# A change to a kernel

A Trainium2 kernel in raw Bass. Each change is traced through the code before it is run; then its result is given, and at the end why.

## The inputs

From the reference program:

~~~python
kernel_name = 'mk_flamingo_gated_d2_seqx_r4_da77c8'
~~~

The reference program's inputs, by name, type and shape:

~~~text
x: float32 [4, 512, 512]
fside_BxS2xS2_0: float32 [4, 512, 512]
ctx_1024: float32 [4, 512, 256]
fside_BxSx2_0: float32 [4, 512, 2]
g_xattn: float32 [2]
g_ffn: float32 [2]
L0_ffn_gate_w: float32 [8, 512]
L0_ffn_gate_b: float32 [8]
L0_ffn_W1: float32 [8, 256, 512]
L0_ffn_W2: float32 [8, 512, 256]
L0_ffn_W3: float32 [8, 256, 512]
L0_ffn_Ws1: float32 [256, 512]
L0_ffn_Ws2: float32 [512, 256]
L0_ffn_Ws3: float32 [256, 512]
L1_xattn_Wq: float32 [512, 512]
L1_xattn_Wkv: float32 [256, 1024]
L1_xattn_Wout: float32 [512, 512]
L1_xattn_bout: float32 [512]
L1_ffn_router_w: float32 [8, 512]
L1_ffn_w1: float32 [8, 512, 128]
L1_ffn_w2: float32 [8, 128, 512]
L1_ffn_w3: float32 [8, 512, 128]
~~~

## The kernel

This version passes the check below. Parts that the changes do not touch are left out, as marked.

~~~python
import math
from contextlib import ExitStack, contextmanager
import numpy as np
import concourse.bass as bass
from concourse import mybir
P = 128
F32 = mybir.dt.float32
BF16 = mybir.dt.bfloat16
F16 = mybir.dt.float16
I32 = mybir.dt.int32
U32 = mybir.dt.uint32
ALU = mybir.AluOpType
# ... lines 13 to 17 left out
ROUNDER = 12582912.0
# ... lines 19 to 22 left out
    def __init__(self, eng, sem, base=0):
        self.eng, self.sem, self.base, self.n = eng, sem, base, 0
    def step(self, ins):
        ins.then_inc(self.sem, 1)
        self.n += 1
    def wait(self):
        self.eng.wait_ge(self.sem, self.base + self.n)
# ... lines 30 to 32 left out
    def sem(name):
        held.append(nc.alloc_semaphore(f"{prefix}{name}"))
        return held[-1]
# ... lines 36 to 49 left out
def flamingo_gated_stack(nc, x, fside_sq, ctx, fside_pos, g_xattn, g_ffn, gate_w, gate_b, W1, W2, W3,
                         Ws1, Ws2, Ws3, Wq, Wkv, Wout, bout, router_w, w1, w2, w3, out):
    NB, S, D = x.shape
    TB = S // P
    NT = NB * TB
    DC = D // P
    with ExitStack() as top:
        X = top.enter_context(nc.sbuf_tensor("X", [P, NT, D], F32))
        identf = top.enter_context(nc.sbuf_tensor("identf", [P, P], F32))
        identb = top.enter_context(nc.sbuf_tensor("identb", [P, P], BF16))
        tg = top.enter_context(nc.sbuf_tensor("tg", [P, 4], F32))
        ln_eps = top.enter_context(nc.sbuf_tensor("ln_eps", [P, 1], F32))
        PS = top.enter_context(nc.psum_tensor("PS", [P, 8, 512], F32))
        tables = nc.dram_tensor("rope_tables", (NB, P, 2, S), F32).ap()
        k_raw = nc.dram_tensor("k_raw", (NB * DC, P, S), F32).ap()
        k_parts = nc.dram_tensor("k_parts", (NB, 3, D, S), BF16).ap()
# ... lines 66 to 83 stand in the diff
    IC = I0 // P
    with ExitStack() as s:
        def sb(name, shape, dt=F32):
            return s.enter_context(nc.sbuf_tensor(name, shape, dt))
        sem = s.enter_context(signals(nc, "l0_"))
        class Linear:
            def __init__(self, n, k, xin, win):
# ... lines 91 to 95 left out
                self.root = sb(f"root{n}", [P, self.kc])
# ... lines 97 to 125 left out
        xh = sb("xh", [P, TB, D])
        guw = sb("guw", [P, 4, D])
        dw = sb("dw", [P, 4, I0])
        stats = sb("stats", [P, NB * TB, 6])
        mv = sb("mv", [P, NB * TB, 2])
        sd = sb("sd", [P, NB * TB])
        rstd = sb("rstd", [P, NB * TB])
# ... lines 133 to 140 left out
        up = Linear("_up", D, xh, guw)
# ... lines 142 to 146 left out
        side = SideJobs(nc, sb, sem, PS, identf, ctx, fside_pos, Wkv, tables_dram, k_raw, v_dram)
# ... lines 148 to 152 left out
        var_ready = sem("var_ready")
        sd_ready = sem("sd_ready")
        shift_ready = sem("shift_ready")
        hs_ready = sem("hs_ready")
        silu_ready = sem("silu_ready")
# ... lines 158 to 163 stand in the diff
        block = s.enter_context(nc.Block())
        @block.sync
        def _(sp):
# ... lines 167 to 170 left out
            sp.dma_start(gates[:, 0:2], g_xattn.partition_broadcast(P)).then_inc(gates_loaded, 16)
            sp.dma_start(gates[:, 2:4], g_ffn.partition_broadcast(P)).then_inc(gates_loaded, 16)
            sp.dma_start(X[:, TB:, :], x_v[:, TB:, :]).then_inc(x_loaded[1], 16)
            for i in range(NB + 1):
                side.sync_store(sp, i, 0)
                if i < NB - 1:
                    sp.wait_ge(up.scales_ready, i + 1)
                    sp.dma_start(guw[:], fside_v[i + 1]).then_inc(up.w_loaded, 16)
                if 1 <= i < NB:
# ... lines 180 to 186 stand in the diff
            pool.memset(identb[:], 0.0).then_inc(consts_ready, 1)
            pool.memset(ln_eps[:], LN_EPS).then_inc(consts_ready, 1)
            pool.wait_ge(consts_ready, 3)
            for m in (identf, identb):
                pool.affine_select(out=m[:], in_=m[:], compare_op=ALU.not_equal, fill=1.0, base=0,
                                   pattern=[[-1, P]], channel_multiplier=1).then_inc(consts_ready, 1)
            pool.memset(before[:], 1.0).then_inc(counting_ready, 1)
            pool.memset(ones_b[:], 1.0).then_inc(counting_ready, 1)
            pool.wait_ge(counting_ready, 2)
            pool.affine_select(out=before[:], in_=before[:], compare_op=ALU.is_gt, fill=0.0, base=0,
                               pattern=[[1, P]], channel_multiplier=-1).then_inc(counting_ready, 1)
            side.pool_start(pool)
            def add_batch(b):
                for t in range(TB):
                    pool.wait_ge(y_ready, b * TB + t + 1)
                    rows = X[:, b * TB + t, :]
                    nc.gpsimd.tensor_tensor(rows, y[:, t, :], rows, ALU.add).then_inc(x_updated, 1)
# ... lines 204 to 338 left out
        def _(act):
            def root(L, b):
                act.wait_ge(L.ratio_ready, b + 1)
                nc.scalar.activation(L.root[:], L.ratio[:], ACT.Sqrt).then_inc(L.root_ready, 1)
# ... lines 343 to 357 left out
            def take_up_w(u, half, bank):
                act.wait_ge(up.wqT_done, 2 * u + half + 1)
                nc.scalar.activation(up.wqT[:, 2 * half:2 * half + 2, :], PS[:, bank:bank + 2, :], ACT.Copy,
                                     bias=-ROUNDER).then_inc(up.wqT_ready, 1)
            def take_down_w(d):
                act.wait_ge(down.wqT_done, d + 1)
                nc.scalar.activation(down.wqT[:], PS[:, 4:6, :], ACT.Copy, bias=-ROUNDER).then_inc(down.wqT_ready, 1)
            def take_down_x(d):
                act.wait_ge(down.xqT_done, d + 1)
                nc.scalar.activation(down.xqT[:], PS[:, 4:7:2, :], ACT.Copy, bias=-ROUNDER).then_inc(down.xqT_ready, 1)
            def norm_root(b):
                tiles = slice(b * TB, (b + 1) * TB)
                act.wait_ge(var_ready, b + 1)
                nc.scalar.activation(sd[:, tiles], mv[:, tiles, 1], ACT.Sqrt, bias=ln_eps[:]).then_inc(sd_ready, 1)
# ... lines 372 to 376 left out
            def normalize(b):
                act.wait_ge(shift_ready, b)
                act.wait_ge(up.x_scaled, b)
                for t in range(b * TB, (b + 1) * TB):
                    last = nc.scalar.activation(xh[:, t % TB, :], X[:, t, :], ACT.Identity, bias=row_shift[:, t % TB:t % TB + 1],
                                                scale=rstd[:, t:t + 1])
                last.then_inc(up.x_ready, 1)
            def bring_root():
                nc.scalar.activation(spare_root[:], ln_eps[:], ACT.Sqrt)
            norm_root(0)
            side.scalar_start(act)
            for i in range(NB):
# ... lines 389 to 396 left out
                root(up, u)
# ... lines 398 to 402 left out
                if d >= 0:
                    root(down, d)
# ... lines 405 to 419 left out
                if u == 0:
                    act.wait_ge(gates_loaded, 32)
                    nc.scalar.activation(tg[:], gates[:], ACT.Tanh).then_inc(tg_ready, 1)
# ... lines 423 to 434 left out
            root(down, d)
# ... lines 436 to 438 left out
            shift_w(down, d)
            take_wsc_row(down, d, 4)
# ... lines 441 to 446 stand in the diff
            side.scalar(act, NB, 6)
        @block.vector
        def _(v):
            ch = Chain(v, steps)
            def row_stats(b):
                tiles = range(b * TB, (b + 1) * TB)
                for t in tiles:
                    ch.step(nc.vector.bn_stats(stats[:, t, :], X[:, t, :]))
                ch.wait()
                for t in tiles:
                    last = nc.vector.bn_aggr(mv[:, t, :], stats[:, t, :])
                last.then_inc(var_ready, 1)
            def row_scales(b):
                tiles = slice(b * TB, (b + 1) * TB)
                v.wait_ge(sd_ready, b + 1)
                ch.step(nc.vector.reciprocal(rstd[:, tiles], sd[:, tiles]))
                ch.wait()
            def row_shifts(b):
                row_scales(b)
                tiles = slice(b * TB, (b + 1) * TB)
                nc.vector.scalar_tensor_tensor(row_shift[:], mv[:, tiles, 0], -1.0, rstd[:, tiles], ALU.mult, ALU.mult).then_inc(shift_ready, 1)
            def normalize(b):
                row_scales(b)
                for t in range(b * TB, (b + 1) * TB):
                    last = nc.vector.tensor_scalar(xh[:, t % TB, :], X[:, t, :], mv[:, t, 0:1], rstd[:, t:t + 1],
                                                   ALU.subtract, ALU.mult)
# ... lines 473 to 481 left out
            def ratio(L, b):
# ... lines 483 to 485 left out
                ch.step(nc.vector.reciprocal(L.inv_w[:], L.amax[:, L.kc:]))
                ch.wait()
                nc.vector.tensor_tensor(L.ratio[:], L.amax[:, 0:L.kc], L.inv_w[:], ALU.mult).then_inc(L.ratio_ready, 1)
            def s_columns(L, b):
                v.wait_ge(L.root_ready, b + 1)
                ch.step(nc.vector.tensor_scalar(L.s_col[:], L.root[:], QUANT_EPS, None, ALU.max))
                ch.wait()
                nc.vector.reciprocal(L.rs_col[:], L.s_col[:]).then_inc(L.s_cols_ready, 1)
# ... lines 494 to 496 left out
            def w_scales(L, b):
# ... lines 498 to 502 left out
                nc.vector.reciprocal(L.inv_scale[:, 4:8], L.scale[:, 4:8]).then_inc(L.scales_ready, 1)
# ... lines 504 to 506 left out
            def x_scales(L, b):
# ... lines 508 to 512 left out
                nc.vector.reciprocal(L.inv_scale[:, 0:4], L.scale[:, 0:4]).then_inc(L.x_scaled, 1)
            def take_up_x(b):
                for half, bank in ((0, 2), (1, 0)):
                    v.wait_ge(up.xqT_done, 2 * b + half + 1)
                    nc.vector.tensor_scalar(up.xqT[:, 2 * half:2 * half + 2, :], PS[:, bank:bank + 2, :], ROUNDER, None,
                                            ALU.subtract).then_inc(up.xqT_ready, 1)
# ... lines 519 to 528 left out
            def gate_scale(b):
                ch.step(nc.vector.tensor_scalar(gated_scale[:], down.scale[:, 0:4], tg[:, 0:1], None, ALU.mult))
                ch.wait()
            def take_down(b, tiles):
                v.wait_ge(down.wsc_row_ready, b + 1)
                if b:
                    v.wait_ge(x_updated, b * TB)
# ... lines 536 to 539 left out
            def add_rows(b, t):
                v.wait_ge(y_ready, b * TB + t + 1)
                rows = X[:, b * TB + t, :]
                nc.vector.tensor_tensor(rows, y[:, t, :], rows, ALU.add).then_inc(x_updated, 1)
# ... lines 544 to 605 left out
            v.wait_ge(down.x_ready, NB * TB)
            scale_w(down, d, 6, 256)
            w_scales(down, d)
# ... lines 609 to 620 stand in the diff
        self.IC = inner // P
        self.NT = tokens // P
        self.tiles = 2 * self.NT + experts - 1
UNROLL = 4
FIRST = 2
class Weights:
    FILLS, RING = 6, 4
    def __init__(self, nc, sb, sem, PS, identf, W13, W2, shared13, shared2, W1_d, W2_d, W3_d, Ws1, Ws2, Ws3):
        self.nc, self.PS, self.identf, self.W13, self.W2 = nc, PS, identf, W13, W2
        self.shared13, self.shared2 = shared13, shared2
        self.E, self.I, self.D = W1_d.shape
# ... lines 632 to 638 left out
        self.sources = [(Ws1.rearrange(rows, p=P), Ws3.rearrange(rows, p=P), Ws2.rearrange(rows, p=P))]
# ... lines 640 to 663 left out
    def scalar(self, act, f):
# ... lines 665 to 667 left out
        else:
            out = self.W13[:, n - 1, part, :] if part < self.DC else self.W2[:, n - 1, part - self.DC, :]
        act.wait_ge(self.filled, f + 1)
        self.nc.scalar.copy(out, self.PS[:, f % self.RING, :]).then_inc(self.taken, 1)
def shared_weights(keep, inner, d):
# ... lines 673 to 679 stand in the diff
    assert NB == 4
    TURNS = (2, 0, 3, 1)
    BUFFER = (0, 1, 0, 0)
    LATE = (2, 3)
    NS = moe.NT // 2
    with ExitStack() as s:
# ... lines 686 to 705 stand in the diff
        rwT_ready = sem("rwT_ready")
        pick_ready = sem("pick_ready")
        var_ready = sem("var_ready")
        sd_ready = sem("sd_ready")
        xh_ready = sem("xh_ready")
        x_turned = sem("x_turned")
        xT_ready = sem("xT_ready")
        xT_stored = sem("xT_stored")
        lT_done = sem("lT_done")
# ... lines 715 to 721 stand in the diff
        router = Router(nc, sb, sem, PS[:, 4, :], moe, before, ones_b, logits, gate_b_row, True, weights, pos,
                        tile_set, token_of, xh[:].rearrange("p t d -> p (t d)").bitcast(F16))
        shared13, shared2 = shared_weights(shared_w, I, D)
        turned = Weights(nc, sb, sem, PS, identf, W13, W2, shared13, shared2, *raw)
# ... lines 726 to 738 left out
        def front(first_set, turn, logit, up, down, set_of, choose, count, place):
# ... lines 740 to 769 left out
            rows(3, (2, 3), last_logits, nothing)
            hidden(4, 1, 0, nothing, count)
            hidden(5, 1, 1, nothing, nothing)
# ... lines 773 to 784 stand in the diff
        @block.vector
        def _(v):
            ch = Chain(v, steps)
            def norm(n):
                b = TURNS[n]
                for t in range(TB):
                    ch.step(nc.vector.bn_stats(stats[:, t, :], X[:, b * TB + t, :]))
                ch.wait()
# ... lines 793 to 804 stand in the diff
                last.then_inc(xh_ready, 1)
            def add(j):
                v.wait_ge(z_ready, j + 1)
                nc.vector.tensor_tensor(X[:, j, :], X[:, j, :], Z[j % ZR][:], ALU.add).then_inc(added, 1)
            for c in range(DC):
                if c == 0:
                    last = nc.vector.tensor_copy(pick[:], identf[:, 0:E])
                else:
# ... lines 813 to 827 stand in the diff
            router.vector_end(v)
        @block.scalar
        def _(act):
            act.wait_ge(rw_turned, 1)
# ... lines 832 to 845 stand in the diff
                        act.wait_ge(lT_done, (1, 3)[n - 2])
                        act.wait_ge(xT_stored, 16 * (n - 1))
                    nc.scalar.copy(xT[BUFFER[n]][:, c, :], PS[:, c, :]).then_inc(xT_ready, 1)
                if n < NB - 1:
                    root(n + 1)
                if TURNS[n] in LATE:
                    act.wait_ge(xT_ready, (n + 1) * DC)
                    act.dma_start(xT_late[TURNS[n] - LATE[0]], xT[BUFFER[n]][:]).then_inc(xT_stored, 16)
# ... lines 854 to 856 left out
                nc.scalar.copy(lT[:], PS[:, 4, :]).then_inc(lT_ready, 1)
            def logit(n):
                b = TURNS[n]
# ... lines 860 to 862 left out
            def take_z(j):
# ... lines 864 to 866 left out
                nc.scalar.activation(Z[j % ZR][:], PS[:, 7, :], ACT.Copy, scale=tgate).then_inc(z_ready, 1)
# ... lines 868 to 875 left out
            front(first_set, turn, logit, take_hidden, take_z, lambda f: turned.scalar(act, f),
                  lambda: router.scalar(act, True), lambda: None, lambda: router.scalar_place(act))
# ... lines 878 to 885 stand in the diff
                    pool.wait_ge(down_done, b * TB)
                nc.gpsimd.tensor_tensor(HT[:, i, :], SG[:], UP[:], ALU.mult).then_inc(HT_ready, 1)
# ... lines 888 to 892 left out
            store(2)
            gate(0, 1)
# ... lines 895 to 901 stand in the diff
                pool.tensor_copy(idx[:, k:k + 1], token_of[:, k:k + 1]).then_inc(first_idx_ready, 1)
                pool.wait_ge(first_idx_ready, k + 1)
                pool.nop(nofuse=True)
                pool.indirect_dma_start(out=rows[k][:], out_offset=None, in_=xn_dram,
                                        in_offset=bass.IndirectOffsetOnAxis(ap=idx[:, k:k + 1].bitcast(U32), axis=0)).then_inc(first_gathered, 16)
# ... lines 907 to 913 stand in the diff
            pe.wait_ge(rwT_ready, 1)
            def first_set():
# ... lines 916 to 928 stand in the diff
                for c in range(DC):
                    pe.wait_ge(xT_ready, n * DC + c + 1)
                    last = nc.tensor.matmul(PS[32 * c:32 * c + 32, 4, :], rwT[:, c, :], xT[BUFFER[n]][:, c, :], start=True, stop=True)
                last.then_inc(lT_done, 1)
            def logit(n):
                pe.wait_ge(lT_ready, n + 1)
                pe.wait_ge(pick_ready, DC)
                for t in range(TB):
                    last = nc.tensor.matmul(PS[:, 4, t * E:(t + 1) * E], lT[:, t * P:(t + 1) * P], pick[:], start=True, stop=True)
# ... lines 938 to 957 left out
class Router:
    def __init__(self, nc, sb, sem, bank, moe, before, ones_b, logits, gate_b_row, softmax_first, weights, pos,
                 tile_set, token_of, onehot):
        self.nc, self.bank, self.moe, self.before, self.ones_b, self.logits = nc, bank, moe, before, ones_b, logits
        self.gate_b_row, self.softmax_first, self.weights, self.pos = gate_b_row, softmax_first, weights, pos
        self.tile_set, self.token_of = tile_set, token_of
        E, NT, R = moe.E, moe.NT, moe.tiles
# ... lines 965 to 1021 left out
        last = [(k, t) for k in range(2) for t in range(self.moe.NT)][-1]
# ... lines 1023 to 1027 left out
    def scalar_place(self, act):
        act.wait_ge(self.placed, 1)
        self.nc.scalar.copy(self.token_of[:], self.bank[:, 0:self.moe.tiles]).then_inc(self.token_of_ready, 1)
# ... lines 1031 to 1038 left out
    def tensor(self, pe):
# ... lines 1040 to 1043 left out
        self.nc.tensor.matmul(self.bank[:, n:2 * n], self.ones_b[:], m, start=True, stop=True).then_inc(self.ranks_done, 1)
    def vector(self, v, meanwhile):
        nc, E, NT, R = self.nc, self.moe.E, self.moe.NT, self.moe.tiles
        ch = Chain(v, self.steps)
# ... lines 1048 to 1058 left out
        if self.softmax_first:
            do(nc.vector.tensor_reduce(self.top[:, 0, :], self.logits[:], AX.X, ALU.max))
            nc.vector.tensor_tensor(self.rank[:], self.logits[:], over_e(self.top[:, 0, :]), ALU.subtract).then_inc(self.shifted, 1)
# ... lines 1062 to 1080 left out
        else:
            v.wait_ge(self.mask_ready, 1)
            nc.vector.tensor_tensor(self.first[:], self.top[:, 1, :], self.top[:, 0, :], ALU.subtract).then_inc(self.shifted, 1)
# ... lines 1084 to 1120 left out
        nc.vector.tensor_copy(self.pos[:], self.posf[:]).then_inc(self.slots_ready, 1)
# ... lines 1122 to 1127 left out
class KeyRotation:
    LAG = 1
    STEPS = 7
    def __init__(self, nc, sb, sem, k_raw, tables_dram, k_parts):
        self.nc, self.k_raw, self.tables_dram, self.k_parts = nc, k_raw, tables_dram, k_parts
        self.NB, _, _, self.S = tables_dram.shape
# ... lines 1134 to 1136 left out
        self.raw = [sb(f"k_raw{k}", [P, 1, self.S]) for k in range(2)]
# ... lines 1138 to 1151 left out
    def sync_start(self, sp):
        sp.dma_start(self.tab[:], self.tables_dram.rearrange("b p k s -> p b k s")).then_inc(self.tab_loaded, 16)
    def sync(self, sp, group, turn):
# ... lines 1155 to 1157 left out
        if unit:
# ... lines 1159 to 1161 left out
            sp.dma_start(self.raw[k][:, 0, :], self.k_raw[bass.ds(m, 1)].rearrange("a p s -> p (a s)")).then_inc(self.raw_loaded[k], 16)
# ... lines 1163 to 1171 left out
    def vector(self, v, group, turn):
# ... lines 1173 to 1177 left out
        raw, swapped, parts = self.raw[k][:], self.swapped[:], self.parts[k]
        ch = Chain(v, self.steps, m * self.STEPS)
# ... lines 1180 to 1190 left out
        else:
# ... lines 1192 to 1201 left out
            nv.tensor_tensor(parts[:, 2:3, :], raw, parts[:, 1:2, :], ALU.subtract).then_inc(self.cut, 1)
def expert_tiles(nc, PS, ident, moe, W13, W2, tile_set, token_of, xn_dram, y_dram, keys, first_rows):
    I, IC, T, dt = moe.I, moe.IC, moe.tiles, moe.dt
    D = xn_dram.shape[1]
    DC = D // P
    U = UNROLL
    with ExitStack() as s:
        def sb(name, shape, dt=F32):
            return s.enter_context(nc.sbuf_tensor(f"{moe.name}_{name}", shape, dt))
        sem = s.enter_context(signals(nc, f"{moe.name}_"))
        idx = sb("idx", [P, U], I32)
        G = first_rows + [sb(f"G{k}", [P, D], dt) for k in range(FIRST, U)]
# ... lines 1214 to 1234 left out
        def pipelined(eng, stages, beside=None):
            deepest = max(lag for _, lag in stages)
            G = 2 * U
# ... lines 1238 to 1259 left out
        def _(pool):
            def gather(j, k):
# ... lines 1262 to 1267 left out
                pool.tensor_copy(idx[:, k:k + 1], token_of[:, bass.ds(j, 1)]).then_inc(idx_ready, 1)
# ... lines 1269 to 1361 left out
class Combine:
    def __init__(self, nc, sb, sem, X, dt, weights, pos, tgate, y_dram, ring, homes=()):
        self.nc, self.X, self.weights, self.pos, self.tgate, self.y_dram, self.ring = nc, X, weights, pos, tgate, y_dram, ring
        self.NT, D = X.shape[1], X.shape[2]
# ... lines 1366 to 1372 left out
    def pool(self, pool, t):
# ... lines 1374 to 1376 left out
        for k in range(2):
            pool.indirect_dma_start(out=self.rows[r][k], out_offset=None, in_=self.y_dram,
                                    in_offset=bass.IndirectOffsetOnAxis(ap=self.pos[:, k, t:t + 1].bitcast(U32), axis=0),
                                    ).then_inc(self.fetched[r], 16)
    def vector_start(self, v):
        self.nc.vector.tensor_scalar(self.tw[:], self.weights[:], self.tgate, None, ALU.mult).then_inc(self.tw_ready, 1)
# ... lines 1383 to 1385 left out
        ch = Chain(v, self.steps, t)
# ... lines 1387 to 1390 left out
def combine_and_store(nc, X, moe, weights, pos, tgate, y_dram, out):
    NT = moe.NT
    with ExitStack() as s:
        def sb(name, shape, dt=F32):
            return s.enter_context(nc.sbuf_tensor(f"{moe.name}c_{name}", shape, dt))
        sem = s.enter_context(signals(nc, f"{moe.name}c_"))
        rows = Combine(nc, sb, sem, X, moe.dt, weights, pos, tgate, y_dram, 4)
# ... lines 1398 to 1413 left out
            for t in range(NT):
                rows.vector(v, t)
# ... lines 1416 to 1422 stand in the diff
    with ExitStack() as s:
        def sb(name, shape, dt=F32):
            return s.enter_context(nc.sbuf_tensor(f"f0_{name}", shape, dt))
        W13 = sb("W13", [P, E, D // P, 2 * I])
        W2T = sb("W2", [P, E, moe.IC, D])
        tile_set = sb("tile_set", [P, moe.tiles], I32)
        token_of = sb("token_of", [P, moe.tiles], I32)
        first_rows = [sb(f"G{k}", [P, D]) for k in range(FIRST)]
# ... lines 1431 to 1437 stand in the diff
    SECOND = {0: 6, 4: 3}
    KINDS = [("x", 0), ("x", 1)] + [("k", n) for n in range(4)] + [("v", n) for n in range(4)]
# ... lines 1440 to 1443 left out
    def __init__(self, nc, sb, sem, PS, identf, ctx, fside_pos, Wkv, tables_dram, k_raw, v_dram):
        self.nc, self.PS, self.bank, self.identf = nc, PS, PS[:, self.BANK, :], identf
        self.fside_pos, self.Wkv, self.tables_dram, self.k_raw, self.v_dram = fside_pos, Wkv, tables_dram, k_raw, v_dram
        self.NB, self.S, C = ctx.shape
        self.NPOS = fside_pos.shape[2]
        self.CC, self.TB, self.D = C // P, self.S // P, Wkv.shape[1] // 2
        self.DC, self.NH = self.D // P, self.D // HEAD
        S = self.S
        assert self.CC == 2 and self.DC == 4 and self.TB == 4
        self.ctx_v = ctx.rearrange("b (t p) c -> b p t c", p=P)
        self.wkv = sb("wkv", [P, self.CC, 2 * self.D])
        self.cin = sb("cin", [P, self.TB, C])
        self.pos = sb("pos", [self.NPOS, S])
# ... lines 1457 to 1504 left out
    def sync_start(self, sp):
        sp.dma_start(self.cin[:], self.ctx_v[0]).then_inc(self.ctx_loaded, 16)
        sp.dma_start(self.pos[:], self.fside_pos[0].rearrange("s p -> p s"), allow_slow_non_contiguous=True).then_inc(self.pos_loaded, 16)
        sp.dma_start(self.wkv[:], self.Wkv.rearrange("(c p) n -> p c n", p=P)).then_inc(self.wkv_loaded, 16)
    def sync_store(self, sp, i, half):
        for b, kind, n in [job for slot in (self.schedule[i][:4], self.schedule[i][4:])[half] for job in slot]:
# ... lines 1511 to 1513 left out
            if kind == "r" and b < self.NB - 1:
                sp.wait_ge(self.made, self.count(b, kind, n))
                sp.dma_start(self.pos[:], self.fside_pos[b + 1].rearrange("s p -> p s"), allow_slow_non_contiguous=True).then_inc(self.pos_loaded, 16)
            if kind == "k":
                sp.wait_ge(self.taken, self.count(b, kind, n))
                sp.dma_start(self.k_raw[b * self.DC + n], self.kf[:, n, :]).then_inc(self.k_stored, 16)
            if kind == "v":
                sp.wait_ge(self.taken, self.count(b, kind, n))
                sp.dma_start(self.v_dram[b, :, :, n, :].rearrange("c p n -> p c n"),
# ... lines 1523 to 1611 left out
        ch = Chain(pool, self.steps_wave, b * self.WAVES)
# ... lines 1613 to 1634 left out
    def pool_tables(self, pool, b):
# ... lines 1636 to 1641 left out
        pool.dma_start(self.tables_dram[b], self.tab[:]).then_inc(self.tab_stored, 16)
    def pool_end(self, pool):
        pool.wait_ge(self.tab_stored, 16 * self.NB)
def rotate_and_cut(eng, ch, src, swapped, turned, tab, n, parts, ready):
# ... lines 1646 to 1660 left out
    eng.tensor_tensor(parts[2], turned, parts[1], ALU.subtract).then_inc(ready, 1)
class LateTiles:
    DOWN = (6, 0, 1, 6, 6, 6, 6, 6)
    def __init__(self, nc, sem, X, PS, identf, late, work, homes):
        keep, self.xT_dram, self.tgate = late
        self.nc, self.X, self.PS, self.identf, self.homes = nc, X, PS, identf, homes
# ... lines 1667 to 1669 left out
        self.I = I = 2 * P
        self.IC = I // P
        self.W13, self.W2 = shared_weights(keep, I, X.shape[2])
# ... lines 1673 to 1689 left out
        last = self.nc.tensor.matmul(self.bank(n), self.homes[k][:, c, t * P:(t + 1) * P], self.W13[:, c, :], start=(c == 0), stop=(c == self.DC - 1))
# ... lines 1691 to 1718 left out
        last = self.nc.tensor.matmul(self.PS[:, self.DOWN[n], :], self.HT[n % 2][:, c * P:(c + 1) * P], self.W2[:, c, :],
                                     start=(c == 0), stop=(c == self.IC - 1))
        if c == self.IC - 1:
            last.then_inc(self.down_done, 1)
    def add(self, v, n):
        v.wait_ge(self.down_done, n + 1)
        x = self.X[:, self.first + n, :]
        self.nc.vector.scalar_tensor_tensor(x, self.PS[:, self.DOWN[n], :], self.tgate, x, ALU.mult, ALU.add).then_inc(self.added, 1)
class LastStage:
    def __init__(self, nc, sem, X, PS, identf, identb, tg, ln_eps, ffn, early, xT, Q6, K6, tab, qf, swapped, parts):
        router_w, w1, w2, w3, out = ffn
        self.nc, self.X, self.PS, self.identf, self.identb, self.ln_eps = nc, X, PS, identf, identb, ln_eps
        self.router_w, self.w1, self.w2, self.w3 = router_w, w1, w2, w3
        self.E, self.D, self.I = E, D, I = w1.shape
        self.NT, self.DC, self.TB = NT, DC, TB = X.shape[1], D // P, 4
        self.NB, self.HE = NT // TB, E // 2
        HE = self.HE
        assert HE * I == 512 and DC == 4 and E * DC == 32
        self.tgate = tg[:, 3:4]
        self.SIDE = PS[:, 7, :]
        self.W13 = early[:].rearrange("p a c d -> p (a c d)").bitcast(BF16).rearrange("p (c m e i) -> p c m e i", c=DC, m=2, e=E)
        self.W2T = K6[0][:].rearrange("p o h s -> p (o h s)").rearrange("p (e d) -> p e d", e=E)
        self.xT = xT
        self.xb = [Q6[0][:, k].rearrange("p h s -> p (h s)").rearrange("p (c n) -> p c n", c=DC) for k in range(2)]
        self.xh = [Z[:].rearrange("p o h s -> p (o h s)").bitcast(F32).rearrange("p (t d) -> p t d", t=TB) for Z in (Q6[1], K6[1])]
# ... lines 1744 to 1750 left out
        self.lT = qf[:, 0, :]
# ... lines 1752 to 1765 left out
        self.rw = parts[:].rearrange("p i s -> p (i s)").bitcast(F32)[0:E, 0:D]
# ... lines 1767 to 1769 left out
        self.stats = piece([NT, 6])
        self.mv = piece([NT, 2])
        self.sd = piece([NT])
        self.rstd = piece([NT])
# ... lines 1774 to 1778 left out
        self.rw_loaded, self.w13_loaded, self.w2_loaded = f1("rw_loaded"), [f1(f"w13_loaded{h}") for h in range(2)], f1("w2_loaded")
        self.consts_ready, self.rw_turned, self.rwT_ready = f1("consts_ready"), f1("rw_turned"), f1("rwT_ready")
        self.pick_ready = f1("pick_ready")
        self.steps_norm, self.var_ready, self.sd_ready, self.xh_ready = f1("steps_norm"), f1("var_ready"), f1("sd_ready"), f1("xh_ready")
# ... lines 1783 to 1794 left out
    def sync(self, sp):
        sp.dma_start(self.rw, self.router_w).then_inc(self.rw_loaded, 16)
# ... lines 1797 to 1800 left out
    def pool_load_up(self, pool, h):
        for e in range(h * self.HE, (h + 1) * self.HE):
            for m, w in enumerate((self.w1, self.w3)):
                pool.dma_start(self.W13[:, :, m, e, :], w[e].rearrange("(c p) i -> p c i", p=P)).then_inc(self.w13_loaded[h], 16)
    def pool_load_down(self, pool):
        pool.dma_start(self.W2T, self.w2.rearrange("e i d -> i e d")).then_inc(self.w2_loaded, 16)
# ... lines 1807 to 1821 left out
    def pool_main(self, pool):
        TB, HE, I = self.TB, self.HE, self.I
# ... lines 1824 to 1847 left out
    def tile_statistics(self, t):
        self.nc.vector.bn_stats(self.stats[:, t, :], self.X[:, t, :]).then_inc(self.steps_norm, 1)
    def aggregates(self, v, b, n=1):
# ... lines 1851 to 1853 left out
        last.then_inc(self.var_ready, n)
# ... lines 1855 to 1858 left out
    def row_roots(self, v, b, n=2):
        v.wait_ge(self.sd_ready, b + n)
        self.nc.vector.reciprocal(self.rstd[:, self.tiles(b, n)], self.sd[:, self.tiles(b, n)]).then_inc(self.roots_ready, 1)
        v.wait_ge(self.roots_ready, 1 if b < 2 else b)
    def normalize(self, v, b):
# ... lines 1864 to 1868 left out
        last.then_inc(self.xh_ready, 1)
    RANK, GATE = 5, 3
    def choose_rank(self, v, b):
        nc, TB, E = self.nc, self.TB, self.E
# ... lines 1873 to 1883 left out
        nc.vector.tensor_tensor(self.shifted, self.logits, self.top.unsqueeze(2).to_broadcast([P, TB, E]), ALU.subtract).then_inc(self.shifted_ready, 1)
# ... lines 1885 to 1893 left out
        nc, TB, E = self.nc, self.TB, self.E
# ... lines 1895 to 1906 left out
    def vector_main(self, v):
        nc, PS, TB, NB, NT = self.nc, self.PS, self.TB, self.NB, self.NT
# ... lines 1909 to 1915 left out
        def add(j):
            v.wait_ge(self.y_done, j + 1)
            nc.vector.scalar_tensor_tensor(self.X[:, j, :], PS[:, 5 + j % 2, :], self.tgate, self.X[:, j, :], ALU.mult, ALU.add).then_inc(self.x_added, 1)
# ... lines 1919 to 1932 left out
    def root(self, act, b, n=2):
        act.wait_ge(self.var_ready, b + n)
        self.nc.scalar.activation(self.sd[:, self.tiles(b, n)], self.mv[:, self.tiles(b, n), 1], ACT.Sqrt, bias=self.ln_eps[:]).then_inc(self.sd_ready, n)
# ... lines 1936 to 1948 left out
    def take_router(self, act, b):
# ... lines 1950 to 1952 left out
        self.nc.scalar.copy(self.lT, self.SIDE).then_inc(self.lT_ready, 1)
    def scalar_main(self, act):
        nc, PS, TB, NB, NT = self.nc, self.PS, self.TB, self.NB, self.NT
# ... lines 1956 to 1985 left out
    def turn_x(self, pe, b, c):
        nc = self.nc
        if (b, c) == (0, 0):
            pe.wait_ge(self.rw_loaded, 16)
# ... lines 1990 to 1993 left out
        if c == 0:
            pe.wait_ge(self.xh_ready, b + 1)
# ... lines 1996 to 2015 left out
        nc, PS, TB, DC, E, HE, NT = self.nc, self.PS, self.TB, self.DC, self.E, self.HE, self.NT
# ... lines 2017 to 2073 left out
def attention(nc, X, PS, identf, identb, ones_b, tg, ln_eps, tgate, Wq, Wout, bout, tables_dram, k_parts, v_dram, routed,
              late_work, ffn):
    NT, D = X.shape[1], X.shape[2]
    NB, TB, DC, S = NT // 4, 4, D // P, 512
# ... lines 2078 to 2091 left out
    with ExitStack() as s:
        def sb(name, shape, dt=F32):
            return s.enter_context(nc.sbuf_tensor(f"a_{name}", shape, dt))
        sem = s.enter_context(signals(nc, "a_"))
        early = sb("early", [P, 2, DC, D])
        wq, xh = early[:, 0], early[:, 1]
# ... lines 2098 to 2104 left out
        E = [keep[:, 0:4 * S].rearrange("p (h s) -> p h s", s=S), sb("E1", [P, 4, S])]
        xT = sb("xT", [P, DC, S])
        stats = sb("stats", [P, TB, 6])
        mv = sb("mv", [P, TB, 2])
        sd = sb("sd", [P, TB])
        rstd = sb("rstd", [P, TB])
# ... lines 2111 to 2121 left out
        weights, pos, ys, ffn_gate = routed
        rows = Combine(nc, sb, sem, X, F32, weights, pos, ffn_gate, ys, 4, [attnT[1][:, d, :] for d in range(DC)])
# ... lines 2124 to 2132 left out
        var_ready, sd_ready, xh_ready, bias_added = sem("var_ready"), sem("sd_ready"), sem("xh_ready"), sem("bias_added")
# ... lines 2134 to 2157 left out
        f1 = LastStage(nc, sem, X, PS, identf, identb, tg, ln_eps, ffn, early, xT, Q6, K6, tab[0], qf, swapped, parts)
# ... lines 2159 to 2162 left out
        def before(b, c, n):
# ... lines 2164 to 2267 left out
        def _(sp):
# ... lines 2269 to 2271 left out
            def load_kv(unit):
# ... lines 2273 to 2280 left out
                sp.dma_start(V[k][:].rearrange("p t h d -> p (t h d)"), v_dram[bass.ds(unit[0], 1), k].rearrange("a p t n -> p (a t n)")).then_inc(kv_loaded[k], 16)
            def turn(b, c):
# ... lines 2283 to 2286 left out
                if unit[1] == 0:
# ... lines 2288 to 2292 left out
                    sp.dma_start(tab[0][:], tables_dram[bass.ds(unit[0], 1)].rearrange("a p k s -> p (a k) s")).then_inc(tab_loaded, 16)
# ... lines 2294 to 2361 left out
        def _(pe):
            B = PS[:, 7, :]
            def do(kind, unit, extra):
# ... lines 2365 to 2371 left out
                if kind == "x":
                    pe.wait_ge(xh_ready, b + 1)
# ... lines 2374 to 2507 left out
        def _(act):
# ... lines 2509 to 2528 left out
            def turn(b, c):
# ... lines 2530 to 2583 left out
                def root(nb):
                    act.wait_ge(var_ready, nb + 1)
                    nc.scalar.activation(sd[:], mv[:, :, 1], ACT.Sqrt, bias=ln_eps[:]).then_inc(sd_ready, 1)
# ... lines 2587 to 2615 left out
        def _(v):
# ... lines 2617 to 2631 left out
            last.then_inc(var_ready, 1)
            v.wait_ge(sd_ready, 1)
# ... lines 2634 to 2637 left out
            last.then_inc(xh_ready, 1)
# ... lines 2639 to 2643 left out
            def turn(b, c):
# ... lines 2645 to 2650 left out
                if measured:
                    chs = Chain(v, steps_norm, measured * NORM)
                    first, collect = MEASURE_AT.get(measured, (0, 4))
                    for t in range(TB):
                        def stat(t=t):
                            v.wait_ge(rows.tile_added, measured * TB + t + 1)
                            if t == 0:
                                v.wait_ge(sd_ready, measured)
                            chs.step(nc.vector.bn_stats(stats[:, t, :], X[:, bass.ds(measured * TB + t, 1), :].rearrange("p a d -> p (a d)")))
                        at(first + t, stat)
                    def aggregate():
# ... lines 2662 to 2665 left out
                        last.then_inc(var_ready, 1)
                    at(collect, aggregate)
                nb = batch_to_norm(b, c)
                if nb is not None:
                    chn = Chain(v, steps_norm, nb * NORM + TB)
                    def normalize(tiles):
                        if tiles[0] == 0:
                            v.wait_ge(sd_ready, nb + 1)
# ... lines 2674 to 2680 left out
                        if tiles[-1] == TB - 1:
                            last.then_inc(xh_ready, 1)
                    def add_bias(tiles):
                        if nb == 0:
                            v.wait_ge(tbias_loaded, 16)
                            nc.vector.tensor_scalar(tbias[:], tbias[:], tgate, None, ALU.mult).then_inc(tbias_ready, 1)
                            v.wait_ge(tbias_ready, 1)
                        if tiles[0] == 0:
                            v.wait_ge(xh_ready, nb + 1)
# ... lines 2690 to 2712 left out
                if is_unit(*m):
                    chm = Chain(v, steps_max, (n_unit(m) - 1) * MAXCUT)
                    def cut_max():
# ... lines 2716 to 2726 left out
                        nc.vector.tensor_tensor(mcut[:, :, 2, :], ntop[:], mcut[:, :, 1, :], ALU.subtract).then_inc(mcut_ready, 1)
# ... lines 2728 to 2753 left out
                if (b, c) == (NB - 1, 2):
                    def first_rows():
# ... lines 2756 to 2821 left out
~~~

## The check

Each version is built for the chip and then run in the instruction-level simulator with its race detector on. The run must end, and the outputs must be finite and agree with the reference within bounds. A version can fail by a data race, a semaphore race, a deadlock, NaN or inf, wrong values, a read of memory that it has not written, or a refusal by the build. The simulator fills memory that was never written with NaN and refuses most reads of bytes that still belong to an earlier tile.

## Change 1, to the kernel above

~~~diff
--- before.py
+++ after.py
@@ -66,18 +66,22 @@
         v_dram = nc.dram_tensor("v_units", (NB, DC, P, TB, (P // HEAD) * 2 * HEAD), F32).ap()
         before = top.enter_context(nc.sbuf_tensor("before", [P, P], BF16))
         ones_b = top.enter_context(nc.sbuf_tensor("ones_b", [P, P], BF16))
-        l0_xattn(nc, X, PS, identf, identb, tg, ln_eps, before, ones_b, x, fside_sq, ctx, g_xattn, g_ffn, fside_pos, Wkv, tables, k_raw, v_dram)
         weights = top.enter_context(nc.sbuf_tensor("l0_weights", [P, 2, NT], F32))
         pos = top.enter_context(nc.sbuf_tensor("l0_pos", [P, 2, NT], I32))
         shared_w = top.enter_context(nc.sbuf_tensor("shared_w", [P, 3 * 2 * D], F32))
         xT_late = nc.dram_tensor("f0_xT", (NB // 2, P, DC, S), F32).ap()
+        lead_xh = shared_w[:, 0:TB * D].rearrange("p (t d) -> p t d", t=TB)
+        lead_rw = shared_w[:, TB * D:(TB + 1) * D]
+        l0_xattn(nc, X, PS, identf, identb, tg, ln_eps, before, ones_b, x, fside_sq, ctx, g_xattn, g_ffn, fside_pos, Wkv, tables, k_raw, v_dram,
+                 (gate_w, lead_rw, lead_xh))
         ys = nc.dram_tensor("f0_y", (l0_moe(NT, W1.shape[0], W1.shape[1]).tiles * P, D), F32).ap()
         l0_ffn(nc, X, PS, identf, tg, ln_eps, before, ones_b, gate_w, gate_b, W1, W2, W3, Ws1, Ws2, Ws3, k_raw, tables, k_parts,
-               weights, pos, ys, shared_w, xT_late)
+               weights, pos, ys, shared_w, xT_late, (lead_rw, lead_xh))
         attention(nc, X, PS, identf, identb, ones_b, tg, ln_eps, tg[:, 1:2], Wq, Wout, bout, tables, k_parts, v_dram,
                   (weights, pos, ys, tg[:, 2:3]), (shared_w, xT_late, tg[:, 2:3]), (router_w, w1, w2, w3, out))
 def l0_xattn(nc, X, PS, identf, identb, tg, ln_eps, before, ones_b, x, fside_sq, ctx, g_xattn, g_ffn, fside_pos, Wkv,
-             tables_dram, k_raw, v_dram):
+             tables_dram, k_raw, v_dram, lead):
+    router_w, lead_rw, lead_xh = lead
     NB, S, D = x.shape
     TB, DC = S // P, D // P
     I0 = ctx.shape[2]
@@ -158,6 +162,9 @@
         x_updated = sem("x_updated")
         steps = sem("vector_steps")
         y_ready = sem("y_ready")
+        lead_loaded, lead_var, lead_sd, lead_ready = sem("lead_loaded"), sem("lead_var"), sem("lead_sd"), sem("lead_ready")
+        lead_tiles = range((NB - 2) * TB, (NB - 1) * TB)
+        at_lead = slice(lead_tiles.start, lead_tiles.stop)
         fside_v = fside_sq.rearrange("b (t p) d -> b p t d", p=P)
         ctx_v = ctx.rearrange("b (t p) d -> b p t d", p=P)
         x_v = x.rearrange("b (t p) d -> p (b t) d", p=P)
@@ -180,7 +187,9 @@
                     sp.wait_ge(down.scales_ready, i)
                     sp.dma_start(dw[:], ctx_v[i]).then_inc(down.w_loaded, 16)
                 side.sync_store(sp, i, 1)
+            sp.dma_start(lead_rw[0:router_w.shape[0], :], router_w).then_inc(lead_loaded, 16)
             side.sync_end(sp)
+            sp.wait_ge(lead_loaded, 16)
         @block.gpsimd
         def _(pool):
             pool.memset(identf[:], 0.0).then_inc(consts_ready, 1)
@@ -441,6 +450,8 @@
             side.scalar(act, NB, 3)
             shift_x(down, d)
             take_down_w(d)
+            act.wait_ge(lead_var, 1)
+            nc.scalar.activation(sd[:, at_lead], mv[:, at_lead, 1], ACT.Sqrt, bias=ln_eps[:]).then_inc(lead_sd, 1)
             side.scalar(act, NB, 4)
             take_down_x(d)
             side.scalar(act, NB, 5)
@@ -609,12 +620,27 @@
             scale_x(down, d, 6, 0)
             x_scales(down, d)
             gate_scale(d)
+            v.wait_ge(x_updated, (NB - 1) * TB)
+            for t in lead_tiles:
+                ch.step(nc.vector.bn_stats(stats[:, t, :], X[:, t, :]))
+            ch.wait()
+            for t in lead_tiles:
+                last = nc.vector.bn_aggr(mv[:, t, :], stats[:, t, :])
+            last.then_inc(lead_var, 1)
+            v.wait_ge(lead_sd, 1)
+            ch.step(nc.vector.reciprocal(rstd[:, at_lead], sd[:, at_lead]))
+            ch.wait()
+            for t in lead_tiles:
+                last = nc.vector.tensor_scalar(lead_xh[:, t - lead_tiles.start, :], X[:, t, :], mv[:, t, 0:1], rstd[:, t:t + 1],
+                                               ALU.subtract, ALU.mult)
+            last.then_inc(lead_ready, 1)
             for t in range(TB):
                 take_down(d, (t,))
                 if t:
                     add_rows(d, t - 1)
             add_rows(d, TB - 1)
             v.wait_ge(x_updated, NB * TB)
+            v.wait_ge(lead_ready, 1)
 class Moe:
     def __init__(self, name, tokens, experts, inner, dt):
         self.name, self.E, self.I, self.dt = name, experts, inner, dt
@@ -673,7 +699,7 @@
     at13 = d // P * 2 * inner
     return (keep[:, 0:at13].rearrange("p (c i) -> p c i", c=d // P), keep[:, at13:at13 + inner // P * d].rearrange("p (c n) -> p c n", n=d))
 def moe_front(nc, X, PS, identf, ln_eps, moe, router_w, before, ones_b, gate_b, weights, pos,
-              tile_set, token_of, xn_dram, W13, W2, shared_w, xT_late, tgate, raw, first_rows):
+              tile_set, token_of, xn_dram, W13, W2, shared_w, xT_late, tgate, raw, first_rows, lead):
     NB, TB = moe.NT // 4, 4
     D = X.shape[2]
     DC, E, I, IC = D // P, moe.E, moe.I, moe.IC
@@ -686,20 +712,19 @@
         def sb(name, shape, dt=F32):
             return s.enter_context(nc.sbuf_tensor(f"{moe.name}r_{name}", shape, dt))
         sem = s.enter_context(signals(nc, f"{moe.name}_"))
+        rw, lead_xh = lead
         xh = sb("xh", [P, TB, D])
         xT = [sb(f"xT{k}", [P, DC, TB * P]) for k in range(2)]
         stats = sb("stats", [P, TB, 6])
         mv = sb("mv", [P, TB, 2])
         sd = sb("sd", [P, TB])
         rstd = sb("rstd", [P, TB])
-        rw = sb("rw", [P, D])
         rwT = sb("rwT", [P, DC, 32])
-        lT = rw
+        lT = sb("lT", [P, D])
         pick = sb("pick", [P, E])
         assert D == TB * P and 32 * DC == P
         logits = sb("logits", [P, moe.NT, E])
         gate_b_row = sb("gate_b", [P, E])
-        rw_loaded = sem("rw_loaded")
         gb_loaded = sem("gb_loaded")
         rw_turned = sem("rw_turned")
         rw_zeroed = sem("rw_zeroed")
@@ -715,7 +740,7 @@
         lT_ready = sem("lT_ready")
         l_turned = sem("l_turned")
         logits_ready = sem("logits_ready")
-        xn_stored = sem("xn_stored")
+        xn_stored, lead_stored = sem("xn_stored"), sem("lead_stored")
         first_idx_ready, first_gathered = sem("first_idx_ready"), sem("first_gathered")
         steps = sem("norm_steps")
         xn_v = xn_dram.rearrange("(b t p) d -> b p t d", p=P, t=TB)
@@ -773,12 +798,13 @@
             rows(6, (4,), nothing, place)
             rows(7, (5, 6), nothing, nothing)
             down(7)
+        def rows_of(n):
+            return xh if n else lead_xh
         def of_batch(b):
             return xT[BUFFER[TURNS.index(b)]]
         block = s.enter_context(nc.Block())
         @block.sync
         def _(sp):
-            sp.dma_start(rw[0:E, :], router_w).then_inc(rw_loaded, 16)
             sp.dma_start(gate_b_row[:], gate_b.partition_broadcast(P)).then_inc(gb_loaded, 16)
             turned.sync(sp)
             sp.wait_ge(xT_stored, 16 * len(LATE))
@@ -793,12 +819,12 @@
                 for t in range(TB):
                     last = nc.vector.bn_aggr(mv[:, t, :], stats[:, t, :])
                 last.then_inc(var_ready, 1)
-                v.wait_ge(sd_ready, n + 1)
+                v.wait_ge(sd_ready, n)
                 ch.step(nc.vector.reciprocal(rstd[:], sd[:]))
                 ch.wait()
-                if n:
+                if n > 1:
                     v.wait_ge(x_turned, n * DC)
-                    v.wait_ge(xn_stored, n * 16)
+                    v.wait_ge(xn_stored, (n - 1) * 16)
                 for t in range(TB):
                     last = nc.vector.tensor_scalar(xh[:, t, :], X[:, b * TB + t, :],
                                                    mv[:, t, 0:1], rstd[:, t:t + 1], ALU.subtract, ALU.mult)
@@ -813,15 +839,15 @@
                     v.wait_ge(pick_ready, c)
                     last = nc.vector.tensor_tensor(pick[:], pick[:], identf[:, c * 32:c * 32 + E], ALU.add)
                 last.then_inc(pick_ready, 1)
-            for n in range(NB):
+            for n in range(1, NB):
                 norm(n)
-            v.wait_ge(xh_ready, NB)
+            v.wait_ge(xh_ready, NB - 1)
             add(0)
             add(1)
             v.wait_ge(logits_ready, NB)
             v.wait_ge(gb_loaded, 16)
             v.wait_ge(x_turned, NB * DC)
-            v.wait_ge(xn_stored, NB * 16)
+            v.wait_ge(xn_stored, (NB - 1) * 16)
             router.vector(v, lambda: add(2))
             for j in range(3, NS):
                 add(j)
@@ -832,14 +858,13 @@
             act.wait_ge(rw_zeroed, 1)
             nc.scalar.copy(rwT[:, :, 0:E], PS[:, 6, 0:DC * E].rearrange("p (c e) -> p c e", e=E)).then_inc(rwT_ready, 1)
             def first_set():
+                act.wait_ge(lead_stored, 16)
                 for f in range(FILLS):
                     turned.scalar(act, f)
             def root(n):
-                act.wait_ge(var_ready, n + 1)
+                act.wait_ge(var_ready, n)
                 nc.scalar.activation(sd[:], mv[:, :, 1], ACT.Sqrt, bias=ln_eps[:]).then_inc(sd_ready, 1)
             def turn(n):
-                if n == 0:
-                    root(0)
                 for c in range(DC):
                     act.wait_ge(x_turned, n * DC + c + 1)
                     if c == 0 and n >= 2:
@@ -878,8 +903,9 @@
         @block.gpsimd
         def _(pool):
             def store(n):
-                pool.wait_ge(xh_ready, n + 1)
-                pool.dma_start(xn_v[TURNS[n]], xh[:]).then_inc(xn_stored, 16)
+                if n:
+                    pool.wait_ge(xh_ready, n)
+                pool.dma_start(xn_v[TURNS[n]], rows_of(n)[:]).then_inc(xn_stored if n else lead_stored, 16)
             def gate(b, i):
                 pool.wait_ge(silu_ready, b * IC + i + 1)
                 if b:
@@ -895,7 +921,8 @@
             store(3)
             gate(1, 0)
             gate(1, 1)
-            pool.wait_ge(xn_stored, 16 * NB)
+            pool.wait_ge(lead_stored, 16)
+            pool.wait_ge(xn_stored, 16 * (NB - 1))
             pool.wait_ge(router.token_of_ready, 1)
             rows, idx = first_rows
             for k in range(FIRST):
@@ -907,7 +934,6 @@
             pool.wait_ge(first_gathered, 16 * FIRST)
         @block.tensor
         def _(pe):
-            pe.wait_ge(rw_loaded, 16)
             for c in range(DC):
                 last = nc.tensor.transpose(PS[:, 6, c * E:(c + 1) * E], rw[0:E, c * P:(c + 1) * P], identf[0:E, 0:E])
             last.then_inc(rw_turned, 1)
@@ -916,13 +942,13 @@
                 for f in range(FILLS):
                     turned.tensor(pe, f)
             def turn(n):
-                pe.wait_ge(xh_ready, n + 1)
                 if n:
+                    pe.wait_ge(xh_ready, n)
                     pe.wait_ge(turned.taken, fills_in_front(n))
                     pe.wait_ge(xT_ready, n * DC)
                 for c in range(DC):
                     for t in range(TB):
-                        last = nc.tensor.transpose(PS[:, c, t * P:(t + 1) * P], xh[:, t, c * P:(c + 1) * P], identf[:])
+                        last = nc.tensor.transpose(PS[:, c, t * P:(t + 1) * P], rows_of(n)[:, t, c * P:(c + 1) * P], identf[:])
                     last.then_inc(x_turned, 1)
                 if n:
                     pe.wait_ge(logits_ready, n)
@@ -1416,7 +1442,7 @@
 def l0_moe(tiles, experts, inner):
     return Moe("f0", tiles * P, experts, inner, F32)
 def l0_ffn(nc, X, PS, identf, tg, ln_eps, before, ones_b, gate_w, gate_b, W1, W2, W3, Ws1, Ws2, Ws3,
-           k_raw, tables_dram, k_parts, weights, pos, ys, shared_w, xT_late):
+           k_raw, tables_dram, k_parts, weights, pos, ys, shared_w, xT_late, lead):
     E, I, D = W1.shape
     NT = X.shape[1]
     moe = l0_moe(NT, E, I)
@@ -1431,7 +1457,7 @@
         first_idx = sb("first_idx", [P, FIRST], I32)
         xn = nc.dram_tensor("f0_xn", (NT * P, D), F32).ap()
         moe_front(nc, X, PS, identf, ln_eps, moe, gate_w, before, ones_b, gate_b, weights, pos, tile_set, token_of, xn,
-                  W13, W2T, shared_w, xT_late, tg[:, 2:3], (W1, W2, W3, Ws1, Ws2, Ws3), (first_rows, first_idx))
+                  W13, W2T, shared_w, xT_late, tg[:, 2:3], (W1, W2, W3, Ws1, Ws2, Ws3), (first_rows, first_idx), lead)
         expert_tiles(nc, PS, identf, moe, W13, W2T, tile_set, token_of, xn, ys, (k_raw, tables_dram, k_parts), first_rows)
 class SideJobs:
     BANK = 7
~~~

### Trace

1. The diff in order.
 - Top: `weights`, `pos` and `shared_w` are allocated before `l0_xattn`; `lead_xh` is `shared_w` columns 0:2048 and `lead_rw` is 2048:2560.
 - `l0_xattn`: four `lead_*` semaphores, tiles `range(8, 12)`.
 - l0 sync: DMA of the router rows into `lead_rw`, with a wait.
 - l0 scalar: Sqrt into `sd[:, 8:12]` after `take_down_w(d)`.
 - l0 vector: statistics, reciprocal and normalize of tiles 8..11 before the last `take_down`.
 - `moe_front`: `rw` comes from `lead`, `lT` becomes its own tensor, `rw_loaded` goes, `lead_stored` arrives, and `rows_of(n)` selects the rows.
 - Counts of `xh_ready`, `var_ready`, `sd_ready` and `xn_stored` drop by one; norm(0) and root(0) go.
 - `first_set` on scalar waits for `lead_stored`.
 - `l0_ffn` and its calls carry `lead`.

2. Shapes and bounds. `shared_w` has 3*2*512 = 3072 columns. `lead_xh` takes 4*512 = 2048 and `lead_rw` 512, ending at 2560. The rearranged AP is [P, 4, 512], so `lead_xh[:, t - 8, :]` uses 0..3. `rows_of(n)[:]` works on both a tensor and an AP. Closed.

3. Space. `l0_xattn` now also holds 12288 + 128 + 128 bytes per partition. Its total cannot be formed, because most of `Linear` and `SideJobs` is left out. In `moe_front`, `rw` [P, 512] is replaced by `lT` [P, 512], so growth there is zero. The l0 growth remains a small unknown.

4. Is batch 2 the right lead, and are its rows final? `TURNS[0]` is 2 and `NB - 2` is 2. The vector waits `x_updated` at 12 before `bn_stats`. The visible `take_down(b, ...)` waits `x_updated` at `b * TB`, which is 12 for d = 3, so this is the wait that already came right after `gate_scale(d)`. The increments of batch 3 come from `add_rows` further on, so 12 means the adds of batches 0..2. Values are final.

5. Can the scalar wait on `lead_var` form a cycle? The vector reaches `lead_var` after `scale_x`, `x_scales`, `gate_scale` and `x_updated` 12. The scalar engine has already issued `shift_x` and `take_down_w`. The remaining question is whether the pool's add of batch 2 needs a scalar side job of slot 4 or later. The pool order is in left-out lines. The add needs `y_ready` 12, which only the previous batch's `take_down` supplies, before the tail. No printed line shows such a cycle.

6. Reuse of `stats`, `mv`, `sd`, `rstd` at 8:12. The first readers include `norm_root(2)` (closed by `sd_ready` on vector), the reciprocal (closed by `ch.wait()`), and scalar `normalize(2)`, which reads `rstd`. The new `rstd` write follows `lead_sd`, posted by a later scalar instruction on a strict FIFO. The new `sd` write follows `lead_var`, itself after the old reciprocal. The new reciprocal is followed by `ch.wait()` before it is used as a scalar, which answers the stale-read warning about same-engine reads in the Trainium skill's VectorE page. `last.then_inc(lead_var, 1)` on the last `bn_aggr` has the same queue order as `row_stats`.

7. Who writes the lead buffers before their reader? `lead_xh` is written by the vector; `v.wait_ge(lead_ready, 1)` ends that program. `lead_rw[0:E]` is written by one DMA, and `sp.wait_ge(lead_loaded, 16)` covers it fully. The `nc.Block` of l0 ends before the next one starts, so PE may transpose `rw[0:E, ...]` at once. Only E partitions are read. No unwritten bytes.

8. Who overwrites them? With I = 256, `at13` = 4*2*256 = 2048, so `shared13` lies over `lead_xh` and `shared2` over `lead_rw`. The writers are the scalar fills. Readers of `lead_xh` are the pool's `store(0)` DMA and PE `turn(0)`. The DMA is closed by `act.wait_ge(lead_stored, 16)` in `first_set`. For PE, scalar `turn(0)` waits `x_turned` 1..4. That helps only if turn(0) precedes first_set. PE `turn(n)` waits `turned.taken` at `fills_in_front(n)` only for n > 0, although both use banks 0..3, so turn(0) is in front of all fills. `lead_rw` is protected by the scalar's opening wait on `rw_turned`.

9. Does `lead_stored` deadlock? If the pool's `gate(0, 0)` stood before `store(0)`, it would need shared weights that need `lead_stored`. Lines 888-892 are left out. In the kernel before the change, batch 0's hidden rows come from turn 1, whose norm waited `xn_stored` 16, posted only by `store(0)`. A gate before that store would have hung already, so `store(0)` is first. It has no wait for n = 0 and starts immediately.

10. Counts in `norm`. n = 1: `var_ready` becomes 1; scalar `turn(0)` calls `root(1)`, which waits 1 and posts `sd_ready` 1; vector waits 1. No wait before writing `xh`, which has no previous reader. n = 2: waits `x_turned` 8 and `xn_stored` 16, so turn 1 and store 1 are done. n = 3: `x_turned` 12, `xn_stored` 32; `xh_ready` ends at 3. PE `turn(1)` waits `xh_ready` 1, and store(3) waits 3. The final `xn_stored` wait is 48 for three stores. All agree.

11. Does scalar turn(0) ever wait on something behind it? It first waits `x_turned` from PE turn(0), which has no wait left in front of its transposes, then `var_ready` 1 from vector norm(1), whose `var_ready` comes ahead of its own waits. No cycle.

12. `xh` as the router's one-hot space: it follows `x_turned` 16 and `xn_stored` 48. Store(0) no longer touches `xh`. The pool's gathers from `xn_dram` wait both `lead_stored` 16 and `xn_stored` 48, so all four batches are in DRAM. `lT` is written over all 128 partitions from bank 4 before being used. Closed.

13. Weighing. The riskiest new access is the fills over `lead_xh`, closed by `act.wait_ge(lead_stored, 16)` plus scalar `turn(0)`'s `x_turned` waits. Leftover doubts are the l0 space total and the pool order in the l0 tail. The forecast is that the version passes.

Verdict before the run: it passes the check (chance of passing: 85 in 100).

### Result

The version passed the check. It also gave the right result on a Trainium2 chip.

## Why change 1 passed

A near version failed with a semaphore race:

~~~text
SemaphoreRace: Activation (I-2460) waits for semaphore $187 f0_xn_stored >= 16, which can be met by Pool (I-2671) (incremented it to 16) and also by Pool (I-2673) (incremented it to 32): on hardware the wait may pass after either.
~~~

From that version to this one:

~~~diff
--- before.py
+++ after.py
@@ -741,5 +741,5 @@
         l_turned = sem("l_turned")
         logits_ready = sem("logits_ready")
-        xn_stored = sem("xn_stored")
+        xn_stored, lead_stored = sem("xn_stored"), sem("lead_stored")
         first_idx_ready, first_gathered = sem("first_idx_ready"), sem("first_gathered")
         steps = sem("norm_steps")
@@ -825,5 +825,5 @@
                 if n > 1:
                     v.wait_ge(x_turned, n * DC)
-                    v.wait_ge(xn_stored, n * 16)
+                    v.wait_ge(xn_stored, (n - 1) * 16)
                 for t in range(TB):
                     last = nc.vector.tensor_scalar(xh[:, t, :], X[:, b * TB + t, :],
@@ -848,5 +848,5 @@
             v.wait_ge(gb_loaded, 16)
             v.wait_ge(x_turned, NB * DC)
-            v.wait_ge(xn_stored, NB * 16)
+            v.wait_ge(xn_stored, (NB - 1) * 16)
             router.vector(v, lambda: add(2))
             for j in range(3, NS):
@@ -859,5 +859,5 @@
             nc.scalar.copy(rwT[:, :, 0:E], PS[:, 6, 0:DC * E].rearrange("p (c e) -> p c e", e=E)).then_inc(rwT_ready, 1)
             def first_set():
-                act.wait_ge(xn_stored, 16)
+                act.wait_ge(lead_stored, 16)
                 for f in range(FILLS):
                     turned.scalar(act, f)
@@ -906,5 +906,5 @@
                 if n:
                     pool.wait_ge(xh_ready, n)
-                pool.dma_start(xn_v[TURNS[n]], rows_of(n)[:]).then_inc(xn_stored, 16)
+                pool.dma_start(xn_v[TURNS[n]], rows_of(n)[:]).then_inc(xn_stored if n else lead_stored, 16)
             def gate(b, i):
                 pool.wait_ge(silu_ready, b * IC + i + 1)
@@ -922,5 +922,6 @@
             gate(1, 0)
             gate(1, 1)
-            pool.wait_ge(xn_stored, 16 * NB)
+            pool.wait_ge(lead_stored, 16)
+            pool.wait_ge(xn_stored, 16 * (NB - 1))
             pool.wait_ge(router.token_of_ready, 1)
             rows, idx = first_rows
~~~

The easiest place to break is `first_set` on ScalarE. Its fills copy the first weight source into `shared_w`, where `shared13` covers the same 2048 columns as `lead_xh`, while the DMA of `store(0)` may still be reading them. `act.wait_ge(lead_stored, 16)` keeps this right, because only `store(0)` increments `lead_stored`.

The near version waited `act.wait_ge(xn_stored, 16)`, with every store on `xn_stored`. Before the change, `norm(1)` waited for `xn_stored` 16 before writing `xh`, so the second store came after the first had landed. Now batch 2's rows sit in `lead_xh`, and `norm(1)` waits for no store. Both stores can therefore be in flight. The message names Pool I-2671 and I-2673, likely `store(0)` and `store(1)`, as both able to meet the wait.

The deciding rule, from the message, is that a wait must not be satisfiable by an increment it does not count, one ordered neither after the wait nor after the increments it counts. The Trainium skill's DMA page gives the chip side: two DMAs in flight on one semaphore can fill each other's count. Whether the near version corrupts data on a chip is not shown.

The three stores left on `xn_stored` stay ordered: `norm(2)` waits for 16 and `norm(3)` for 32 before `xh` is rewritten.

The trace in hindsight. The forecast was right. Step 8 decided it, with steps 9 and 10: the fills wait for `lead_stored`, and the remaining stores are counted 16, 32, 48. No step asked whether a single semaphore could be met by two stores, the near version's fault.

False words: step 4, "the wait that already came right after `gate_scale(d)`"; `take_down` first waits for `down.wsc_row_ready`. Step 11, "`var_ready` comes ahead of its own waits"; `ch.wait()` stands before it.

Steps 5, 8 and 9 leaned on left-out order. The build and run settle the space doubt of step 3 and the deadlock doubt of step 5.

To carry over. When the first of several DMA stores gets its own source buffer and the next no longer waits for it, check every wait on their shared semaphore for a count that either store can supply.
